# First full two-layer GNN kernel: windowed and scattered edge passes, the tensor-product message, and both residual layer norms

A Trainium2 kernel in raw Bass, reviewed for correctness before it was run.

## The reference

~~~python
import numpy as np
import jax
import jax.numpy as jnp
def _softmax(x, axis=-1):
    return jax.nn.softmax(x, axis=axis)
def _gelu(x):
    return jax.nn.gelu(x, approximate=True)
def _silu(x):
    return jax.nn.silu(x)
def _sigmoid(x):
    return jax.nn.sigmoid(x)
def _layernorm(x, axis=-1, eps=1e-05):
    m = jnp.mean(x, axis=axis, keepdims=True)
    v = jnp.var(x, axis=axis, keepdims=True)
    return (x - m) / jnp.sqrt(v + eps)
def _scatter_add(tgt, idx, src, axis=0):
    return tgt.at[idx].add(src)
def _segment_sum(src, seg, n):
    return jax.ops.segment_sum(src, seg, n)
kernel_name = 'mk_gnn_resnorm_d2_gnn_r8_06acff'
def setup_inputs(seed: int=0):
    np.random.seed(seed)
    _w = jnp.asarray
    def _rec_inputs():
        import jax
        import jax.numpy as jnp
        _gk = jax.random.key(seed)
        x = -0.0005121 + 1.001 * jax.random.normal(jax.random.fold_in(_gk, 1), (12500, 32), jnp.float32)
        src = jax.random.randint(jax.random.fold_in(_gk, 2), (200000,), 0, 12500, jnp.int32)
        dst = jnp.minimum((12500 * jax.random.uniform(jax.random.fold_in(_gk, 3), (200000,)) ** 2.0).astype(jnp.int32), 99999)
        _o = jnp.argsort(dst, stable=True)
        src = src[_o]
        dst = dst[_o]
        edge_attr_4 = 0.00109026 + 0.999989 * jax.random.normal(jax.random.fold_in(_gk, 12), (200000, 4), jnp.float32)
        edge_attr_8 = jax.random.uniform(jax.random.fold_in(_gk, 13), (200000, 8), jnp.float32, 0.0, 1)
        edge_weight = jax.random.uniform(jax.random.fold_in(_gk, 14), (200000,), jnp.float32, 0.0, 1)
        return (x, src, dst, edge_attr_4, edge_attr_8, edge_weight)
    x, src, dst, edge_attr_4, edge_attr_8, edge_weight = _rec_inputs()
    def _L0_gnn_setup():
        import jax, jax.numpy as jnp
        import numpy as np
        N_NODES = 12500
        N_EDGES = 200000
        D_FEAT = 32
        key = jax.random.key(seed)
        k1, k2, k3, k4 = jax.random.split(key, 4)
        features = jax.random.normal(k1, (N_NODES, D_FEAT), dtype=jnp.float32)
        row = jax.random.randint(k2, (N_EDGES,), 0, N_NODES, dtype=jnp.int32)
        col = jax.random.randint(k3, (N_EDGES,), 0, N_NODES, dtype=jnp.int32)
        edge_weight = jax.random.uniform(k4, (N_EDGES,), dtype=jnp.float32)
        return {'features': features, 'row': row, 'col': col, 'edge_weight': edge_weight}
    _L0_gnn_all = _L0_gnn_setup()
    _L0_gnn_in = {k: v for k, v in _L0_gnn_all.items() if k in ()}
    del _L0_gnn_all
    def _L1_gnn_setup():
        import jax, jax.numpy as jnp
        import numpy as np
        MUL = 8
        INV_SQRT3 = float(1.0 / np.sqrt(3.0))
        A_SCALAR = float(np.sqrt(1.0 / 128.0))
        A_VECTOR = float(np.sqrt(3.0 / 128.0))
        SQRT2 = float(np.sqrt(2.0))
        N_NODES, N_EDGES, NUM_BASIS, HIDDEN = (6250, 100000, 8, 256)
        WEIGHT_NUMEL = 4 * MUL * MUL
        k = jax.random.split(jax.random.key(seed), 7)
        node_features = jax.random.normal(k[0], (N_NODES, 4 * MUL), jnp.float32)
        edge_src = jax.random.randint(k[1], (N_EDGES,), 0, N_NODES)
        edge_dst = jax.random.randint(k[2], (N_EDGES,), 0, N_NODES)
        edge_sh = jax.random.normal(k[3], (N_EDGES, 4), jnp.float32)
        edge_scalars = jax.random.uniform(k[4], (N_EDGES, NUM_BASIS), jnp.float32)
        fc_w1 = jax.random.normal(k[5], (NUM_BASIS, HIDDEN), jnp.float32)
        fc_w2 = jax.random.normal(k[6], (HIDDEN, WEIGHT_NUMEL), jnp.float32)
        return dict(node_features=node_features, edge_src=edge_src, edge_dst=edge_dst, edge_sh=edge_sh, edge_scalars=edge_scalars, fc_w1=fc_w1, fc_w2=fc_w2)
    _L1_gnn_all = _L1_gnn_setup()
    _L1_gnn_in = {k: v for k, v in _L1_gnn_all.items() if k in ('fc_w1', 'fc_w2')}
    del _L1_gnn_all
    return {'x': x, 'src': src, 'dst': dst, 'edge_attr_4': edge_attr_4, 'edge_attr_8': edge_attr_8, 'edge_weight': edge_weight, 'L1_gnn_fc_w1': _L1_gnn_in['fc_w1'], 'L1_gnn_fc_w2': _L1_gnn_in['fc_w2']}
def reference(x, src, dst, edge_attr_4, edge_attr_8, edge_weight, L1_gnn_fc_w1, L1_gnn_fc_w2):
    import jax
    import jax.numpy as jnp
    def _L0_gnn_ref(features, row, col, edge_weight):
        import jax, jax.numpy as jnp
        import numpy as np
        N_NODES = 12500
        N_EDGES = 200000
        D_FEAT = 32
        gathered = features[col] * edge_weight[:, None]
        out = jax.ops.segment_sum(gathered, row, num_segments=N_NODES)
        return out
    def _L1_gnn_ref(node_features, edge_src, edge_dst, edge_sh, edge_scalars, fc_w1, fc_w2):
        import jax, jax.numpy as jnp
        import numpy as np
        MUL = 8
        INV_SQRT3 = float(1.0 / np.sqrt(3.0))
        A_SCALAR = float(np.sqrt(1.0 / 128.0))
        A_VECTOR = float(np.sqrt(3.0 / 128.0))
        SQRT2 = float(np.sqrt(2.0))
        N_NODES, N_EDGES, NUM_BASIS, HIDDEN = (6250, 100000, 8, 256)
        WEIGHT_NUMEL = 4 * MUL * MUL
        N = node_features.shape[0]
        E = edge_src.shape[0]
        h = jax.nn.relu(edge_scalars @ (fc_w1 * (1.0 / np.sqrt(NUM_BASIS)))) * SQRT2
        w = (h @ (fc_w2 * (1.0 / np.sqrt(HIDDEN)))).reshape(E, 4, MUL, MUL)
        x = node_features[edge_src]
        s1 = x[:, :MUL]
        v1 = x[:, MUL:].reshape(E, MUL, 3)
        s2 = edge_sh[:, 0]
        v2 = edge_sh[:, 1:4]
        out_s = A_SCALAR * (jnp.einsum('eu,euw->ew', s1 * s2[:, None], w[:, 0]) + INV_SQRT3 * jnp.einsum('eui,ei,euw->ew', v1, v2, w[:, 1]))
        out_v = A_VECTOR * INV_SQRT3 * (jnp.einsum('eu,euw,ei->ewi', s1, w[:, 2], v2) + jnp.einsum('eui,euw->ewi', v1 * s2[:, None, None], w[:, 3]))
        edge_features = jnp.concatenate([out_s, out_v.reshape(E, 3 * MUL)], axis=1)
        node_out = jax.ops.segment_sum(edge_features, edge_dst, num_segments=N)
        return node_out * (1.0 / np.sqrt(E / N))
    x = _layernorm(x + _L0_gnn_ref(x, src, dst, edge_weight), axis=-1)
    x = _layernorm(x + _L1_gnn_ref(x, src, dst, edge_attr_4, edge_attr_8, L1_gnn_fc_w1, L1_gnn_fc_w2), axis=-1)
    return x
_drawn_inputs = setup_inputs
def setup_inputs(seed=0):
    import zlib
    import numpy as np
    out = dict(_drawn_inputs(seed))
    spreads = {}
    factors = {}
    for name, (base, spread) in spreads.items():
        noise = np.random.default_rng([zlib.crc32(name.encode()), seed]).standard_normal(out[name].shape)
        drawn = base * np.exp(spread * noise) if base else spread * noise
        out[name] = jnp.asarray(drawn.astype(out[name].dtype))
    for name, factor in factors.items():
        out[name] = (out[name] * factor).astype(out[name].dtype)
    return out
~~~

## The kernel

A first version; none has passed the check yet.

The kernel runs both graph layers on one core with hand-written semaphores, 512 edges per step over 392 steps. Layer 0 exploits the sorted `dst`: it picks source rows from a 128-row window with a one-hot matmul, merges duplicate targets with an equality matmul, and scatter-adds into four DRAM tables. Layer 1 gathers rows by `src`, builds the edge weights with a three-way bf16 split of the first matmul, forms the tensor product on the Vector engine and sums into a sliding window. A flag computed on chip chooses this path or a general one when a block of edges spans more than one window.

~~~python
from contextlib import ExitStack
import concourse.bass as bass
from concourse import mybir
F32 = mybir.dt.float32
BF16 = mybir.dt.bfloat16
I32 = mybir.dt.int32
ALU = mybir.AluOpType
ACT = mybir.ActivationFunctionType
AX_X = mybir.AxisListType.X
P = 128
N, E, D = 12500, 200000, 32
MUL, BASIS, HID = 8, 8, 256
T = 4
SB = P * T
U = 8
TURNS = -(-E // (SB * U))
NSB = TURNS * U
EP = NSB * SB
NJ = -(-N // P)
NP = P * NJ
ROWS = NP + P
WIN = P
SLOTS = 4
PRIME = 4
EPS = 1e-5
ESCOLS = 8 * EP // P
ESPART = ESCOLS // 8
NSPLIT = 3
KROWS = NSPLIT * NSPLIT * BASIS
CHUNK = 4
def after(s):
    return s + (1 + PRIME)
def spread(ap, axis, count):
    ap = ap.unsqueeze(axis)
    shape = list(ap.shape)
    shape[axis] = count
    return ap.to_broadcast(shape)
def gnn_kernel(nc, x, src, dst, first, weight, sh, es, w1, w2, out):
    tables = [nc.dram_tensor(f"table{t}", [ROWS, D], F32, kind="Internal").ap() for t in range(T)]
    nodes1 = nc.dram_tensor("nodes1", [NP, D], F32, kind="Internal").ap()
    es_split = nc.dram_tensor("es_split", [NSPLIT * BASIS, EP], BF16, kind="Internal").ap()
    ctx = ExitStack()
    with ctx:
        def sb(name, shape, dt=F32):
            return ctx.enter_context(nc.sbuf_tensor(name, shape, dt))
        def sem(name):
            return ctx.enter_context(nc.semaphore(name))
        src_i = sb("src_i", [P, NSB * T], I32)
        dst_i = sb("dst_i", [P, NSB * T], I32)
        first_i = sb("first_i", [P, NSB], I32)
        rel = sb("rel", [P, NSB * T])
        wgt = sb("wgt", [P, NSB * T])
        sh_sb = sb("sh_sb", [P, NSB * T * 4])
        big = sb("big", [P, ROWS])
        x1 = sb("x1", [P, NJ * D])
        work = sb("work", [P, NJ * D])
        stat = sb("stat", [P, 4, NJ])
        iota_sb = sb("iota_sb", [P, P])
        tri = sb("tri", [P, P])
        ident = sb("ident", [P, P])
        identb = sb("identb", [P, P], BF16)
        onescol = sb("onescol", [P, 1])
        zeros = sb("zeros", [P, ROWS // P * D])
        trash = sb("trash", [P, 1])
        eps = sb("eps", [P, 1])
        ext = sb("ext", [P, 8])
        flag_i = sb("flag_i", [1, 1], I32)
        w1s = sb("w1s", [KROWS, 6, HID])
        w1p = sb("w1p", [KROWS, NSPLIT, HID], BF16)
        w1m = sb("w1m", [KROWS, NSPLIT])
        w1k = sb("w1k", [KROWS, HID], BF16)
        w2s = sb("w2s", [P, 2, HID])
        keyf = sb("keyf", [P, 2, T])
        oh_b = sb("oh_b", [P, 2, T, WIN], BF16)
        oht = sb("oht", [P, 2, T, P])
        oh = sb("oh", [P, 2, T, WIN])
        same = sb("same", [P, 2, T, P])
        junk = sb("junk", [P, P])
        dup = sb("dup", [P, 2, 3, T])
        xwin = sb("xwin", [P, SLOTS, D])
        msg = sb("msg", [P, 2, T, D])
        comb = sb("comb", [P, SLOTS, T, D])
        sidx = sb("sidx", [P, SLOTS, T], I32)
        gidx = sb("gidx", [P, SLOTS, T], I32)
        gat = sb("gat", [P, SLOTS, T, D])
        hs = sb("hs", [KROWS, 2, CHUNK * SB], BF16)
        hT = sb("hT", [P, 2, 2, SB])
        vv = sb("vv", [P, T, MUL, 3])
        vdot = sb("vdot", [P, T, MUL])
        prod_s = sb("prod_s", [P, T, MUL, 2 * MUL])
        prod_b = sb("prod_b", [P, T, MUL, MUL])
        prod_v = sb("prod_v", [P, 3, T, MUL, MUL])
        side = sb("side", [P, T, 4, MUL])
        ps_w = ctx.enter_context(nc.psum_tensor("ps_w", [P, 4, 512], F32))
        ps_h = ctx.enter_context(nc.psum_tensor("ps_h", [P, 2, 512], F32))
        ps_d = ctx.enter_context(nc.psum_tensor("ps_d", [P, 512], F32))
        ps_a = ctx.enter_context(nc.psum_tensor("ps_a", [P, 512], F32))
        es_f = big[:, 0:ESPART]
        es_r = big[:, ESPART:2 * ESPART]
        es_b = [big[:, (4 + m) * ESPART // 2:(5 + m) * ESPART // 2].bitcast(BF16) for m in range(NSPLIT)]
        iota_ps = ps_d[:, 0:P]
        red = ps_d[:, P:P + T * 6 * MUL].rearrange("p (t c w) -> p t c w", t=T, c=6)
        oht_ps = ps_w[:, 0, 0:SB // 2].bitcast(BF16).rearrange("p (t e) -> p t e", t=T)
        x_ps = ps_w[:, 1, 0:T * D].rearrange("p (t f) -> p t f", t=T)
        key_ps0 = ps_w[:, 2, :].rearrange("p (t e) -> p t e", t=T)
        comb_ps0 = ps_w[:, 3, 0:T * D].rearrange("p (t f) -> p t f", t=T)
        key_ps1 = ps_a[:, :].rearrange("p (t e) -> p t e", t=T)
        comb_ps1 = ps_a[:, 0:T * D].rearrange("p (t f) -> p t f", t=T)
        s_edges, s_w, s_sh, s_wload, s_init = map(sem, ("s_edges", "s_w", "s_sh", "s_wload", "s_init"))
        s_const, s_iotab, s_zero, s_step, s_flag, s_flagps = map(
            sem, ("s_const", "s_iotab", "s_zero", "s_step", "s_flag", "s_flagps"))
        s_w1k, s_w2, s_link, s_ext = sem("s_w1k"), sem("s_w2"), sem("s_link"), sem("s_ext")
        s_es, s_esa, s_esb, s_esr, s_esc, s_esout = map(
            sem, ("s_es", "s_esa", "s_esb", "s_esr", "s_esc", "s_esout"))
        s_tab = sem("s_tab")
        s_x1out, s_out = sem("s_x1out"), sem("s_out")
        s_turned, s_turned_read = sem("s_turned"), sem("s_turned_read")
        s_landed = [sem(f"s_landed{n}") for n in range(2)]
        s_centred = [sem(f"s_centred{n}") for n in range(2)]
        s_squared = [sem(f"s_squared{n}") for n in range(2)]
        s_summed = [sem(f"s_summed{n}") for n in range(2)]
        s_std = [sem(f"s_std{n}") for n in range(2)]
        s_normed = [sem(f"s_normed{n}") for n in range(2)]
        def layer_sems(n):
            return {name: sem(f"{name}{n}") for name in (
                "keyf", "oh", "oht_ps", "oht", "key_ps", "same", "key_free", "sidx", "x_ps",
                "msg", "comb_ps", "comb", "retired", "gidx", "hps0", "hps1", "ht0", "ht1",
                "w_ps", "w_free", "pre", "dot", "ps", "pv", "pb", "rs", "rv", "rb", "scaled",
                "cross", "outer", "acc", "added")}
        L = [layer_sems(0), layer_sems(1)]
        s_xwin = [sem(f"s_xwin{q}") for q in range(SLOTS)]
        s_gat = [[sem(f"s_gat{n}_{q}") for q in range(SLOTS)] for n in range(2)]
        s_scat = [[sem(f"s_scat{n}_{t}") for t in range(T)] for n in range(2)]
        s_hs = [sem(f"s_hs{b}") for b in range(2)]
        block = ctx.enter_context(nc.Block())
        def sweep(eng, step):
            with eng.Fori(0, TURNS - 1) as i:
                for k in range(U):
                    step(i * U + k, k, i, lambda d: True)
            for k in range(U):
                step((TURNS - 1) * U + k, k, TURNS - 1, lambda d: k + d < U)
        def uses(i, k):
            return i * (U // SLOTS) + k // SLOTS
        def both(eng, program):
            eng.wait_ge(s_flag, 1)
            flag = eng.value_load(flag_i[0:1, 0:1], min_val=0, max_val=1)
            with eng.If(flag == 0):
                program(True)
            with eng.Else():
                program(False)
        @block.sync
        def _(eng):
            eng.dma_start(dst_i[:, :], dst).then_inc(s_edges, 16)
            eng.dma_start(first_i[:, :], first).then_inc(s_edges, 16)
            eng.dma_start(src_i[:, :], src).then_inc(s_edges, 16)
            eng.dma_start(wgt[:, :], weight).then_inc(s_w, 16)
            for q in range(NSPLIT * NSPLIT):
                eng.dma_start(w1s[q * BASIS:(q + 1) * BASIS, 0, :], w1).then_inc(s_wload, 16)
            eng.dma_start(w2s[:, :, :], w2.rearrange("(c p) n -> p c n", c=2)).then_inc(s_wload, 16)
            eng.dma_start(sh_sb[:, :], sh).then_inc(s_sh, 16)
            eng.dma_start(tables[0].rearrange("(p r) f -> p (r f)", p=P),
                          x.rearrange("(p r) f -> p (r f)", p=P)).then_inc(s_init, 16)
            eng.wait_ge(s_zero, 1)
            for t in range(1, T):
                eng.dma_start(tables[t].rearrange("(p r) f -> p (r f)", p=P), zeros[:, :]).then_inc(s_init, 16)
            es_out = es_split.rearrange("(m r) (c n) -> m (r c) n", m=NSPLIT, c=P // BASIS)
            es_in = es.rearrange("r (c n) -> (r c) n", c=P // BASIS)
            for q in range(8):
                if q:
                    eng.wait_ge(s_esout, 48 * q)
                eng.dma_start(es_f, es_in[:, q * ESPART:(q + 1) * ESPART]).then_inc(s_es, 16)
                eng.wait_ge(s_esc, q + 1)
                for m in range(NSPLIT):
                    eng.dma_start(es_out[m, :, q * ESPART:(q + 1) * ESPART], es_b[m]).then_inc(s_esout, 16)
            def load_tables():
                for t in range(T):
                    eng.dma_start(big[:, t * NJ * D:(t + 1) * NJ * D],
                                  tables[t][0:NP, :].rearrange("(p r) f -> p (r f)", p=P)).then_inc(s_tab, 16)
            def program(fast):
                if fast:
                    def window(s, k, i, more):
                        base = eng.value_load(first_i[0:1, bass.ds(s, 1)], min_val=0, max_val=N - 1)
                        eng.wait_ge(L[0]["x_ps"], after(s - SLOTS))
                        eng.dma_start(xwin[:, k % SLOTS, :], x[bass.ds(base, WIN), :]).then_inc(s_xwin[k % SLOTS], 16)
                    eng.wait_ge(s_edges, 48)
                    sweep(eng, window)
                eng.wait_ge(s_esout, 48 * 8)
                eng.wait_ge(s_landed[0], 1)
                load_tables()
                eng.wait_ge(s_normed[0], 1)
                eng.dma_start(nodes1.rearrange("(p r) f -> p (r f)", p=P), x1[:, :]).then_inc(s_x1out, 16)
                if not fast:
                    eng.wait_ge(s_tab, 16 * T)
                    for t in range(T):
                        eng.dma_start(tables[t].rearrange("(p r) f -> p (r f)", p=P), zeros[:, :]).then_inc(s_init, 16)
                def scalars(s, k, i, more):
                    if k % CHUNK:
                        return
                    eng.wait_ge(L[1]["hps1"], after(s - CHUNK - 1))
                    b = k // CHUNK
                    for m in range(NSPLIT):
                        eng.dma_start(hs[m * NSPLIT * BASIS:(m + 1) * NSPLIT * BASIS, b, :],
                                      es_split[:, bass.ds(s * SB, CHUNK * SB)]).then_inc(s_hs[b], 16)
                sweep(eng, scalars)
                if not fast:
                    eng.wait_ge(s_landed[1], 1)
                    load_tables()
                eng.wait_ge(s_normed[1], 1)
                eng.dma_start(out.rearrange("(p r) f -> p (r f)", p=P), work[:, :]).then_inc(s_out, 16)
                eng.wait_ge(s_x1out, 16)
                eng.wait_ge(s_out, 16)
            both(eng, program)
        @block.gpsimd
        def _(eng):
            nc.gpsimd.memset(zeros[:, :], 0.0).then_inc(s_zero, 1)
            nc.gpsimd.iota(iota_sb[:, :], pattern=[[1, P]], base=0, channel_multiplier=0,
                           allow_small_or_imprecise_dtypes=True).then_inc(s_const, 1)
            nc.gpsimd.iota(trash[:, :], pattern=[[0, 1]], base=NP, channel_multiplier=1,
                           allow_small_or_imprecise_dtypes=True).then_inc(s_const, 1)
            nc.gpsimd.memset(eps[:, :], EPS).then_inc(s_const, 1)
            nc.gpsimd.memset(onescol[:, :], 1.0).then_inc(s_const, 1)
            nc.gpsimd.memset(tri[:, :], 1.0).then_inc(s_const, 1)
            nc.gpsimd.memset(ident[:, :], 0.0).then_inc(s_const, 1)
            nc.gpsimd.memset(identb[:, :], 0.0).then_inc(s_const, 1)
            nc.gpsimd.memset(w1m[:, :], 1.0).then_inc(s_const, 1)
            eng.wait_ge(s_const, 8)
            nc.gpsimd.affine_select(out=tri[:, :], in_=tri[:, :], compare_op=ALU.is_gt, fill=0.0,
                                    base=0, pattern=[[-1, P]], channel_multiplier=1).then_inc(s_const, 1)
            for m in (ident, identb):
                nc.gpsimd.affine_select(out=m[:, :], in_=m[:, :], compare_op=ALU.not_equal, fill=1.0,
                                        base=0, pattern=[[-1, P]], channel_multiplier=1).then_inc(s_const, 1)
            nc.gpsimd.affine_select(out=w1m[:, :], in_=w1m[:, :], compare_op=ALU.is_ge, fill=0.0,
                                    base=0, pattern=[[-NSPLIT * BASIS, NSPLIT]],
                                    channel_multiplier=1).then_inc(s_const, 1)
            eng.wait_ge(s_const, 12)
            nc.gpsimd.affine_select(out=w1m[:, :], in_=w1m[:, :], compare_op=ALU.is_ge, fill=0.0,
                                    base=NSPLIT * BASIS - 1, pattern=[[NSPLIT * BASIS, NSPLIT]],
                                    channel_multiplier=-1).then_inc(s_const, 1)
            def gather(n, s, k, i, table):
                q = k % SLOTS
                eng.wait_ge(L[n]["gidx"], after(s))
                eng.wait_ge(L[n]["msg" if n == 0 else "pv"], after(s - SLOTS))
                for t in range(T):
                    nc.gpsimd.indirect_dma_start(
                        out=gat[:, q, t, :], out_offset=None, in_=table,
                        in_offset=bass.IndirectOffsetOnAxis(ap=gidx[:, q, t:t + 1], axis=0),
                    ).then_inc(s_gat[n][q], 16)
            def scatter(n, s, k, i):
                q = k % SLOTS
                eng.wait_ge(L[n]["comb"], after(s))
                eng.wait_ge(L[n]["sidx"], after(s))
                for t in range(T):
                    eng.wait_ge(s_scat[n][t], s * 16)
                    nc.gpsimd.indirect_dma_start(
                        out=tables[t], out_offset=bass.IndirectOffsetOnAxis(ap=sidx[:, q, t:t + 1], axis=0),
                        in_=comb[:, q, t, :], in_offset=None, compute_op=ALU.add,
                    ).then_inc(s_scat[n][t], 16)
                eng.sem_inc(L[n]["retired"], 1)
            def program(fast):
                eng.wait_ge(s_init, 16 * T)
                eng.sem_inc(L[0]["retired"], PRIME)
                if fast:
                    sweep(eng, lambda s, k, i, more: scatter(0, s, k, i))
                else:
                    for k in range(2):
                        gather(0, k, k, 0, x)
                    def step(s, k, i, more):
                        if more(2):
                            gather(0, s + 2, k + 2, i, x)
                        scatter(0, s, k, i)
                    sweep(eng, step)
                for t in range(T):
                    eng.wait_ge(s_scat[0][t], NSB * 16)
                eng.sem_inc(s_landed[0], 1)
                eng.wait_ge(s_x1out, 16)
                if fast:
                    sweep(eng, lambda s, k, i, more: gather(1, s, k, i, nodes1))
                else:
                    eng.wait_ge(s_init, 32 * T)
                    eng.sem_inc(L[1]["retired"], PRIME)
                    for k in range(2):
                        gather(1, k, k, 0, nodes1)
                    def step(s, k, i, more):
                        if more(2):
                            gather(1, s + 2, k + 2, i, nodes1)
                        scatter(1, s, k, i)
                    sweep(eng, step)
                    for t in range(T):
                        eng.wait_ge(s_scat[1][t], NSB * 16)
                    eng.sem_inc(s_landed[1], 1)
            both(eng, program)
        @block.scalar
        def _(eng):
            eng.wait_ge(s_const, 13)
            nc.scalar.activation(iota_ps, iota_sb[:, :], ACT.Copy).then_inc(s_iotab, 1)
            for q in range(8):
                eng.wait_ge(s_es, 16 * (q + 1))
                nc.scalar.activation(es_b[0], es_f, ACT.Copy).then_inc(s_esa, 1)
                eng.wait_ge(s_esr, q + 1)
                nc.scalar.activation(es_b[1], es_r, ACT.Copy).then_inc(s_esb, 1)
            def index(n, s, k, i, ids):
                eng.wait_ge(s_gat[n][k % SLOTS], uses(i, k) * 16 * T)
                nc.scalar.activation(gidx[:, k % SLOTS, :], ids[:, bass.ds(s * T, T)], ACT.Copy)\
                    .then_inc(L[n]["gidx"], 1)
            def one_hot_out(s, k):
                eng.wait_ge(L[0]["oht_ps"], after(s))
                nc.scalar.activation(oht[:, k % 2, :, :], oht_ps, ACT.Copy).then_inc(L[0]["oht"], 1)
            def comb_out(n, s, k):
                eng.wait_ge(L[n]["comb_ps"], after(s))
                eng.wait_ge(L[n]["retired"], s + (PRIME - 2))
                nc.scalar.activation(comb[:, k % SLOTS, :, :], comb_ps0 if n == 0 else comb_ps1, ACT.Copy)\
                    .then_inc(L[n]["comb"], 1)
            def hidden(s, k):
                for c in range(2):
                    eng.wait_ge(L[1][f"hps{c}"], after(s))
                    nc.scalar.activation(hT[:, k % 2, c, :], ps_h[:, c, :], ACT.Relu,
                                         scale=(2.0 / BASIS) ** 0.5).then_inc(L[1][f"ht{c}"], 1)
            def norm(n):
                eng.wait_ge(s_centred[n], 1)
                nc.scalar.activation(big[:, 0:NJ * D], work[:, :], ACT.Square).then_inc(s_squared[n], 1)
                eng.wait_ge(s_summed[n], 1)
                nc.scalar.activation(stat[:, 2, :], stat[:, 1, :], ACT.Sqrt, bias=eps[:, :],
                                     scale=1.0 / D).then_inc(s_std[n], 1)
            def program(fast):
                eng.sem_inc(L[0]["comb"], PRIME)
                eng.sem_inc(L[0]["oht"], PRIME)
                eng.sem_inc(L[0]["gidx"], PRIME)
                eng.sem_inc(L[1]["gidx"], PRIME)
                eng.sem_inc(L[1]["comb"], PRIME)
                eng.sem_inc(L[1]["ht0"], PRIME)
                eng.sem_inc(L[1]["ht1"], PRIME)
                eng.wait_ge(s_edges, 48)
                if fast:
                    one_hot_out(0, 0)
                else:
                    for k in range(3):
                        index(0, k, k, 0, dst_i)
                def step0(s, k, i, more):
                    if not fast and more(3):
                        index(0, s + 3, k + 3, i, dst_i)
                    if fast and more(1):
                        one_hot_out(s + 1, k + 1)
                    comb_out(0, s, k)
                sweep(eng, step0)
                norm(0)
                for k in range(3):
                    index(1, k, k, 0, src_i)
                for k in range(2):
                    hidden(k, k)
                def step1(s, k, i, more):
                    if more(3):
                        index(1, s + 3, k + 3, i, src_i)
                    if more(2):
                        hidden(s + 2, k + 2)
                    if not fast:
                        comb_out(1, s, k)
                sweep(eng, step1)
                norm(1)
            both(eng, program)
        @block.tensor
        def _(eng):
            eng.wait_ge(s_const, 13)
            eng.wait_ge(s_step, 4)
            nc.tensor.matmul(ps_a[0:1, 0:1], ext[:, 4:5], onescol[:, :], start=True, stop=True).then_inc(s_flagps, 1)
            def one_hot_turn(s, k):
                eng.wait_ge(L[0]["oh"], after(s))
                eng.wait_ge(L[0]["oht"], after(s - 1))
                for t in range(T):
                    last = nc.tensor.transpose(oht_ps[:, t, :], oh_b[:, k % 2, t, :], identb[:, :])
                last.then_inc(L[0]["oht_ps"], 1)
            def keys(n, s, k):
                eng.wait_ge(L[n]["keyf"], after(s))
                eng.wait_ge(L[n]["key_free"], after(s - 1))
                if n == 1:
                    eng.wait_ge(L[1]["comb"], after(s - 1))
                for t in range(T):
                    last = nc.tensor.transpose((key_ps0 if n == 0 else key_ps1)[:, t, :],
                                               keyf[:, k % 2, t:t + 1].to_broadcast([P, P]), ident[:, :])
                last.then_inc(L[n]["key_ps"], 1)
            def pick(s, k, i):
                eng.wait_ge(L[0]["oht"], after(s))
                eng.wait_ge(s_xwin[k % SLOTS], uses(i, k) * 16 + 16)
                eng.wait_ge(L[0]["msg"], after(s - 1))
                for t in range(T):
                    last = nc.tensor.matmul(x_ps[:, t, :], oht[:, k % 2, t, :], xwin[:, k % SLOTS, :],
                                            start=True, stop=True)
                last.then_inc(L[0]["x_ps"], 1)
            def combine(n, s, k):
                eng.wait_ge(L[n]["msg"], after(s))
                eng.wait_ge(L[n]["same"], after(s))
                eng.wait_ge(L[n]["comb"], after(s - 1))
                if n == 1:
                    eng.wait_ge(L[1]["key_free"], after(s))
                for t in range(T):
                    last = nc.tensor.matmul((comb_ps0 if n == 0 else comb_ps1)[:, t, :],
                                            same[:, k % 2, t, :], msg[:, k % 2, t, :], start=True, stop=True)
                last.then_inc(L[n]["comb_ps"], 1)
            def hidden(s, k, i):
                b = k // CHUNK % 2
                if k % CHUNK == 0:
                    eng.wait_ge(s_hs[b], (i + k // U) * (16 * NSPLIT) + 16 * NSPLIT)
                for c in range(2):
                    eng.wait_ge(L[1][f"ht{c}"], after(s - 1))
                    nc.tensor.matmul(ps_h[:, c, :], w1k[:, c * P:(c + 1) * P],
                                     hs[:, b, k % CHUNK * SB:(k % CHUNK + 1) * SB], start=True, stop=True)\
                        .then_inc(L[1][f"hps{c}"], 1)
            def weights(s, k):
                for c in range(2):
                    eng.wait_ge(L[1][f"ht{c}"], after(s))
                eng.wait_ge(L[1]["pb"], after(s - 2))
                for t in range(T):
                    at = 2 * (k % 2) + t // 2
                    for c in range(2):
                        last = nc.tensor.matmul(ps_w[:, at, t % 2 * HID:(t % 2 + 1) * HID],
                                                hT[:, k % 2, c, t * P:(t + 1) * P], w2s[:, c, :],
                                                start=(c == 0), stop=(c == 1))
                last.then_inc(L[1]["w_ps"], 1)
            def window_sum(s, k):
                eng.wait_ge(L[1]["msg"], after(s))
                eng.wait_ge(L[1]["added"], after(s - 1))
                for t in range(T):
                    last = nc.tensor.matmul(ps_a[0:D, 0:WIN], msg[:, k % 2, t, :], oh[:, k % 2, t, :],
                                            start=(t == 0), stop=(t == T - 1))
                last.then_inc(L[1]["acc"], 1)
            def program(fast):
                for name in ("oht_ps", "key_ps", "x_ps", "comb_ps"):
                    eng.sem_inc(L[0][name], PRIME)
                for name in ("hps0", "hps1", "w_ps", "acc", "key_ps", "comb_ps"):
                    eng.sem_inc(L[1][name], PRIME)
                if fast:
                    one_hot_turn(0, 0)
                keys(0, 0, 0)
                def step0(s, k, i, more):
                    if more(1):
                        if fast:
                            one_hot_turn(s + 1, k + 1)
                        keys(0, s + 1, k + 1)
                    if fast:
                        pick(s, k, i)
                    combine(0, s, k)
                sweep(eng, step0)
                eng.wait_ge(s_w1k, 1)
                eng.wait_ge(s_w2, 1)
                eng.wait_ge(s_normed[0], 1)
                hidden(0, 0, 0)
                hidden(1, 1, 0)
                weights(0, 0)
                def step1(s, k, i, more):
                    if more(2):
                        hidden(s + 2, k + 2, i)
                    if more(1):
                        weights(s + 1, k + 1)
                    if fast:
                        window_sum(s, k)
                    else:
                        keys(1, s, k)
                        combine(1, s, k)
                sweep(eng, step1)
                if fast:
                    eng.wait_ge(L[1]["added"], after(NSB - 1))
                    eng.wait_ge(L[1]["pb"], after(NSB - 1))
                    acc_v = big[0:D, 0:NP].rearrange("f (p j) -> f j p", j=NJ)
                    for j in range(NJ):
                        if j % 16 == 0 and j >= 64:
                            eng.wait_ge(s_turned_read, j // 16 - 3)
                        last = nc.tensor.transpose(ps_w[:, j // 16 % 4, j % 16 * D:(j % 16 + 1) * D],
                                                   acc_v[:, j, :], ident[0:D, 0:D])
                        if j % 16 == 15 or j == NJ - 1:
                            last.then_inc(s_turned, 1)
            both(eng, program)
        @block.vector
        def _(eng):
            V = nc.vector
            eng.wait_ge(s_edges, 48)
            rel_v = rel[:, :].rearrange("p (s t) -> p s t", t=T)
            V.tensor_tensor(rel_v, dst_i[:, :].rearrange("p (s t) -> p s t", t=T),
                            spread(first_i[:, :], 2, T), ALU.subtract).then_inc(s_step, 1)
            eng.wait_ge(s_step, 1)
            V.tensor_reduce(ext[:, 0:1], rel[:, :], AX_X, ALU.max).then_inc(s_step, 1)
            V.tensor_reduce(ext[:, 1:2], rel[:, :], AX_X, ALU.min).then_inc(s_step, 1)
            eng.wait_ge(s_step, 3)
            V.tensor_scalar(ext[:, 2:3], ext[:, 0:1], WIN - 0.5, None, ALU.is_gt).then_inc(s_ext, 1)
            V.tensor_scalar(ext[:, 3:4], ext[:, 1:2], -0.5, None, ALU.is_lt).then_inc(s_ext, 1)
            eng.wait_ge(s_ext, 2)
            V.tensor_tensor(ext[:, 4:5], ext[:, 2:3], ext[:, 3:4], ALU.add).then_inc(s_step, 1)
            eng.wait_ge(s_flagps, 1)
            V.tensor_scalar(flag_i[:, :], ps_a[0:1, 0:1], 0.5, None, ALU.is_gt).then_inc(s_flag, 1)
            eng.wait_ge(s_wload, 16 * 10)
            eng.wait_ge(s_const, 13)
            w = lambda j: w1s[:, j, :]
            chain = [0]
            def link(ins):
                chain[0] += 1
                ins.then_inc(s_link, 1)
                eng.wait_ge(s_link, chain[0])
            link(V.tensor_copy(w1p[:, 0, :], w(0)))
            link(V.tensor_tensor(w(1), w(0), w1p[:, 0, :], ALU.subtract))
            link(V.tensor_copy(w1p[:, 1, :], w(1)))
            link(V.tensor_tensor(w(2), w(1), w1p[:, 1, :], ALU.subtract))
            link(V.tensor_copy(w1p[:, 2, :], w(2)))
            link(V.tensor_scalar(w(3), w1p[:, 0, :], w1m[:, 0:1], None, ALU.mult))
            link(V.scalar_tensor_tensor(w(4), w1p[:, 1, :], w1m[:, 1:2], w(3), ALU.mult, ALU.add))
            V.scalar_tensor_tensor(w1k[:, :], w1p[:, 2, :], w1m[:, 2:3], w(4), ALU.mult, ALU.add)\
                .then_inc(s_w1k, 1)
            scale = (1.0 / HID ** 0.5) * (1.0 / 128.0) ** 0.5 / (E / N) ** 0.5
            link(V.tensor_scalar(w2s[:, :, :], w2s[:, :, :], scale, None, ALU.mult))
            V.tensor_scalar(w2s[:, :, 2 * MUL * MUL:3 * MUL * MUL], w2s[:, :, 2 * MUL * MUL:3 * MUL * MUL],
                            1.0 / 3.0 ** 0.5, None, ALU.mult).then_inc(s_w2, 1)
            for q in range(8):
                eng.wait_ge(s_esa, q + 1)
                V.tensor_tensor(es_r, es_f, es_b[0], ALU.subtract).then_inc(s_esr, 1)
                eng.wait_ge(s_esb, q + 1)
                V.tensor_tensor(es_b[2], es_r, es_b[1], ALU.subtract).then_inc(s_esc, 1)
            def key_cast(n, s, k, ids):
                V.tensor_copy(keyf[:, k % 2, :], ids[:, bass.ds(s * T, T)]).then_inc(L[n]["keyf"], 1)
            def one_hot(n, s, k):
                V.tensor_tensor((oh_b if n == 0 else oh)[:, k % 2, :, :], spread(iota_ps, 1, T),
                                spread(rel[:, bass.ds(s * T, T)], 2, WIN), ALU.is_equal)\
                    .then_inc(L[n]["oh"], 1)
            def dedupe(n, s, k):
                b = k % 2
                key_ps = key_ps0 if n == 0 else key_ps1
                eng.wait_ge(L[n]["keyf"], after(s))
                eng.wait_ge(L[n]["key_ps"], after(s))
                eng.wait_ge(L[n]["comb"], after(s - 2))
                V.tensor_tensor(same[:, b, :, :], key_ps, spread(keyf[:, b, :], 2, P), ALU.is_equal)\
                    .then_inc(L[n]["same"], 1)
                for t in range(T):
                    last = V.scalar_tensor_tensor(junk[:, :], key_ps[:, t, :], keyf[:, b, t:t + 1], tri[:, :],
                                                  ALU.is_equal, ALU.mult, accum_out=dup[:, b, 0, t:t + 1])
                last.then_inc(L[n]["key_free"], 1)
                V.tensor_scalar(dup[:, b, 1, :], keyf[:, b, :], -1.0, trash[:, :], ALU.mult, ALU.add)\
                    .then_inc(L[n]["scaled"], 1)
                eng.wait_ge(L[n]["key_free"], after(s))
                eng.wait_ge(L[n]["scaled"], after(s * 2))
                V.scalar_tensor_tensor(dup[:, b, 2, :], dup[:, b, 0, :], 0.5, dup[:, b, 1, :],
                                       ALU.is_gt, ALU.mult).then_inc(L[n]["scaled"], 1)
                eng.wait_ge(L[n]["scaled"], after(s * 2 + 1))
                eng.wait_ge(L[n]["retired"], s + (PRIME - 2))
                V.tensor_tensor(sidx[:, k % SLOTS, :], dup[:, b, 2, :], keyf[:, b, :], ALU.add)\
                    .then_inc(L[n]["sidx"], 1)
            def message(s, k, i, fast):
                if fast:
                    eng.wait_ge(L[0]["x_ps"], after(s))
                    rows = x_ps
                else:
                    eng.wait_ge(s_gat[0][k % SLOTS], uses(i, k) * 16 * T + 16 * T)
                    rows = gat[:, k % SLOTS, :, :]
                V.tensor_tensor(msg[:, k % 2, :, :], rows, spread(wgt[:, bass.ds(s * T, T)], 2, D), ALU.mult)\
                    .then_inc(L[0]["msg"], 1)
            def turned(n, s, k):
                key_cast(n, s, k, src_i)
            def sh_at(s):
                return sh_sb[:, bass.ds(s * (4 * T), 4 * T)].rearrange("p (t c) -> p t c", t=T)
            def pre(s, k, i):
                q = k % SLOTS
                eng.wait_ge(s_gat[1][q], uses(i, k) * 16 * T + 16 * T)
                V.tensor_tensor(vv[:, :, :, :], gat[:, q, :, MUL:D].rearrange("p t (u i) -> p t u i", i=3),
                                spread(sh_at(s)[:, :, 1:4], 2, MUL), ALU.mult).then_inc(L[1]["pre"], 1)
            def tensor_product(s, k):
                q = k % SLOTS
                wv = ps_w[:, 2 * (k % 2):2 * (k % 2) + 2, :].rearrange("p b (t n) -> p (b t) n", t=2)
                m2 = MUL * MUL
                eng.wait_ge(L[1]["w_ps"], after(s))
                V.tensor_tensor(prod_s[:, :, :, :], wv[:, :, 0:2 * m2].rearrange("p t (u w) -> p t u w", u=MUL),
                                spread(gat[:, q, :, 0:MUL], 3, 2 * MUL), ALU.mult).then_inc(L[1]["ps"], 1)
                eng.wait_ge(L[1]["pre"], after(s))
                V.tensor_reduce(vdot[:, :, :], vv[:, :, :, :], AX_X, ALU.add).then_inc(L[1]["dot"], 1)
                vec = gat[:, q, :, MUL:D].rearrange("p t (u i) -> p t u i", i=3)
                for c in range(3):
                    last = V.tensor_tensor(prod_v[:, c, :, :, :],
                                           wv[:, :, 3 * m2:4 * m2].rearrange("p t (u w) -> p t u w", u=MUL),
                                           spread(vec[:, :, :, c], 3, MUL), ALU.mult)
                last.then_inc(L[1]["pv"], 1)
                eng.wait_ge(L[1]["dot"], after(s))
                V.tensor_tensor(prod_b[:, :, :, :], wv[:, :, 2 * m2:3 * m2].rearrange("p t (u w) -> p t u w", u=MUL),
                                spread(vdot[:, :, :], 3, MUL), ALU.mult).then_inc(L[1]["pb"], 1)
                eng.wait_ge(L[1]["ps"], after(s))
                for c, at in ((0, 0), (1, 4)):
                    last = V.tensor_reduce(red[:, :, at, :],
                                           prod_s[:, :, :, c * MUL:(c + 1) * MUL].rearrange("p t u w -> p t w u"),
                                           AX_X, ALU.add)
                last.then_inc(L[1]["rs"], 1)
                eng.wait_ge(L[1]["pv"], after(s))
                for c in range(3):
                    last = V.tensor_reduce(red[:, :, 1 + c, :],
                                           prod_v[:, c, :, :, :].rearrange("p t u w -> p t w u"), AX_X, ALU.add)
                last.then_inc(L[1]["rv"], 1)
                eng.wait_ge(L[1]["pb"], after(s))
                V.tensor_reduce(side[:, :, 0, :], prod_b[:, :, :, :].rearrange("p t u w -> p t w u"),
                                AX_X, ALU.add).then_inc(L[1]["rb"], 1)
                eng.wait_ge(L[1]["rs"], after(s))
                V.tensor_tensor(side[:, :, 1:4, :], spread(red[:, :, 4, :], 2, 3),
                                spread(sh_at(s)[:, :, 1:4], 3, MUL), ALU.mult).then_inc(L[1]["cross"], 1)
                eng.wait_ge(L[1]["rv"], after(s))
                V.tensor_tensor(red[:, :, 0:4, :], red[:, :, 0:4, :], spread(spread(sh_at(s)[:, :, 0], 2, 4), 3, MUL),
                                ALU.mult).then_inc(L[1]["outer"], 1)
                eng.wait_ge(L[1]["cross"], after(s))
                eng.wait_ge(L[1]["outer"], after(s))
                eng.wait_ge(L[1]["rb"], after(s))
                V.tensor_tensor(msg[:, k % 2, :, :].rearrange("p t (c w) -> p t c w", c=4),
                                red[:, :, 0:4, :], side[:, :, :, :], ALU.add).then_inc(L[1]["msg"], 1)
            def add_window(s, k):
                base = eng.value_load(first_i[0:1, bass.ds(s, 1)], min_val=0, max_val=N - 1)
                eng.wait_ge(L[1]["acc"], after(s))
                eng.wait_ge(L[1]["added"], after(s - 1))
                V.tensor_tensor(big[0:D, bass.ds(base, WIN)], ps_a[0:D, 0:WIN], big[0:D, bass.ds(base, WIN)],
                                ALU.add).then_inc(L[1]["added"], 1)
            def table_sum():
                for t in range(1, T):
                    V.tensor_tensor(work[:, :], big[:, 0:NJ * D] if t == 1 else work[:, :],
                                    big[:, t * NJ * D:(t + 1) * NJ * D], ALU.add).then_inc(s_link, 1)
                    chain[0] += 1
                    eng.wait_ge(s_link, chain[0])
            def norm(n, dest):
                zv = work[:, :].rearrange("p (j f) -> p j f", f=D)
                link(V.tensor_reduce(stat[:, 0, :], zv, AX_X, ALU.add))
                link(V.tensor_scalar(stat[:, 3, :], stat[:, 0, :], -1.0 / D, None, ALU.mult))
                V.tensor_tensor(zv, zv, spread(stat[:, 3, :], 2, D), ALU.add).then_inc(s_centred[n], 1)
                eng.wait_ge(s_squared[n], 1)
                V.tensor_reduce(stat[:, 1, :], big[:, 0:NJ * D].rearrange("p (j f) -> p j f", f=D),
                                AX_X, ALU.add).then_inc(s_summed[n], 1)
                eng.wait_ge(s_std[n], 1)
                link(V.reciprocal(stat[:, 3, :], stat[:, 2, :]))
                V.tensor_tensor(dest[:, :].rearrange("p (j f) -> p j f", f=D), zv,
                                spread(stat[:, 3, :], 2, D), ALU.mult).then_inc(s_normed[n], 1)
            def program(fast):
                saved = chain[0]
                for name in ("keyf", "oh", "same", "key_free", "scaled", "sidx", "msg"):
                    eng.sem_inc(L[0][name], PRIME)
                for name in ("keyf", "oh", "same", "key_free", "scaled", "sidx", "msg", "pre", "dot", "ps",
                             "pv", "pb", "rs", "rv", "rb", "cross", "outer", "added"):
                    eng.sem_inc(L[1][name], PRIME)
                eng.wait_ge(s_iotab, 1)
                eng.wait_ge(s_w, 16)
                key_cast(0, 0, 0, src_i)
                if fast:
                    one_hot(0, 0, 0)
                dedupe(0, 0, 0)
                def step0(s, k, i, more):
                    if more(1):
                        key_cast(0, s + 1, k + 1, src_i)
                        if fast:
                            one_hot(0, s + 1, k + 1)
                        dedupe(0, s + 1, k + 1)
                    message(s, k, i, fast)
                sweep(eng, step0)
                eng.wait_ge(s_tab, 16 * T)
                table_sum()
                norm(0, x1)
                if fast:
                    link(V.memset(big[0:D, :], 0.0))
                eng.wait_ge(s_sh, 16)
                def step1(s, k, i, more, head=False):
                    if fast:
                        one_hot(1, s, k)
                    else:
                        key_cast(1, s, k, dst_i)
                        dedupe(1, s, k)
                    pre(s, k, i)
                    tensor_product(s, k)
                    if fast:
                        add_window(s, k)
                sweep(eng, step1)
                if fast:
                    for g in range(-(-NJ // 16)):
                        eng.wait_ge(s_turned, g + 1)
                        j0, j1 = 16 * g, min(NJ, 16 * g + 16)
                        part = ps_w[:, g % 4, 0:(j1 - j0) * D].rearrange("p (j f) -> p j f", f=D)
                        last = add_nodes(j0, j1, part)
                        last.then_inc(s_turned_read, 1)
                else:
                    eng.wait_ge(s_tab, 32 * T)
                    table_sum()
                    link(V.tensor_copy(big[:, 0:NJ * D], work[:, :]))
                    link(add_nodes(0, NJ, big[:, 0:NJ * D].rearrange("p (j f) -> p j f", f=D)))
                norm(1, work)
                chain[0] = saved
            def add_nodes(j0, j1, part):
                xv = x1[:, j0 * D:j1 * D].rearrange("p (j f) -> p j f", f=D)
                wv = work[:, j0 * D:j1 * D].rearrange("p (j f) -> p j f", f=D)
                V.tensor_tensor(wv[:, :, 0:MUL], xv[:, :, 0:MUL], part[:, :, 0:MUL], ALU.add)
                return V.tensor_tensor(wv[:, :, MUL:D].rearrange("p j (w i) -> p j w i", i=3),
                                       xv[:, :, MUL:D].rearrange("p j (w i) -> p j w i", i=3),
                                       part[:, :, MUL:D].rearrange("p j (i w) -> p j w i", i=3), ALU.add)
            both(eng, program)
def kernel(x, src, dst, edge_attr_4, edge_attr_8, edge_weight, L1_gnn_fc_w1, L1_gnn_fc_w2):
    import numpy as np
    import concourse.bacc as bacc
    from concourse.bass_utils import run_bass_kernel_spmd
    def edges(a, how="constant"):
        a = np.pad(np.asarray(a), [(0, EP - E)] + [(0, 0)] * (a.ndim - 1), mode=how)
        return a.reshape(NSB, P, T, -1)
    def on_partitions(a):
        return np.ascontiguousarray(a.transpose(1, 0, 2, 3).reshape(P, -1))
    targets = edges(dst, "edge")
    w2 = np.asarray(L1_gnn_fc_w2).reshape(HID, 4, MUL, MUL)
    w2 = np.concatenate([w2[:, 0:3:2].transpose(0, 2, 1, 3).reshape(HID, -1),
                         w2[:, 1].reshape(HID, -1), w2[:, 3].reshape(HID, -1)], axis=1)
    arrays = {
        "x": np.pad(np.asarray(x), [(0, ROWS - N), (0, 0)]),
        "src": on_partitions(edges(src)),
        "dst": on_partitions(targets),
        "first": np.ascontiguousarray(np.broadcast_to(targets[:, 0, 0, 0], (P, NSB))),
        "weight": on_partitions(edges(edge_weight)),
        "sh": on_partitions(edges(edge_attr_4)),
        "es": np.ascontiguousarray(edges(edge_attr_8).transpose(3, 0, 2, 1).reshape(BASIS, EP)),
        "w1": np.ascontiguousarray(L1_gnn_fc_w1),
        "w2": np.ascontiguousarray(w2),
    }
    nc = bacc.Bacc("TRN2", target_bir_lowering=False, num_devices=1)
    args = [nc.dram_tensor(name, a.shape, mybir.dt.from_np(a.dtype), kind="ExternalInput").ap()
            for name, a in arrays.items()]
    out = nc.dram_tensor("out", (NP, D), F32, kind="ExternalOutput").ap()
    gnn_kernel(nc, *args, out)
    r = run_bass_kernel_spmd(nc, [arrays], core_ids=[0])
    return r.results[0]["out"][0:N]
~~~

## The check

The check is the build for the chip, then a run in the instruction-level simulator with its race detector on. The run must end, and the outputs must be finite and agree with the reference within bounds. The ways it can end:

A. it passes
B. a data race: two accesses to the same memory (SBUF, PSUM or DRAM) that nothing orders, a PSUM bank conflict among them
C. a semaphore race: a wait that different increments can meet, or an increment or clear that is not ordered with a wait and can change what the wait sees
D. deadlock or hang: instructions wait on each other for ever, whether the build finds the cycle, the simulator stops, or the run times out
E. NaN or inf turns up in an output or on the way
F. wrong values: finite, but they differ from the reference by more than the check allows
G. a read of memory that was never written or still holds another tile's data, or an access out of bounds
H. the build refuses the kernel: no space, an operand or instruction that the hardware rules do not allow, or a check of the builder such as low-precision accumulation
I. the chip stops the program with an error

## The review, before the run

**Path taken.** `dst` is 12500·u² sorted, so 512 edges span at most about 64 nodes, below `WIN` = 128. The flag is 0 and the run takes `program(True)`.

**Space.** SBUF sums to about 198,000 bytes per partition, under the roughly 208 KiB usable. PSUM is 4+2+1+1 = 8 banks. About 126 semaphores are named. Safe.

**Primes.** Each primed semaphore starts at 4 and `after(s)` is s+5, so `after(s-1)` at s=0 is met by the prime alone. Every primed name waited on in the fast path is primed by the engine that later increments it.

**Layer 0 buffers.**
- `oht_ps`, `x_ps`, `key_ps0` and `comb_ps0` sit in separate banks. Rewrites wait on `oht`, `msg`, `key_free` and `comb` of step s-1.
- `same` waits for `comb` of s-2. `oh_b` is covered by `x_ps` through `message`.
- `comb` and `sidx` slots: `retired >= s+2` means scatter s-3 was issued, so scatter s-4 had landed. This matches four slots.
- Each table has one scatter in flight (`s_scat[n][t], s * 16`), and indices are unique after the trash-row trick.

**Layer 1 buffers.**
- `gat` is released by `pv`, its last reader. `gidx` waits for `uses*64`.
- `hs` is released by `hps1` of s-5, and its waits need all 48 counts.
- `hT` is safe because `hidden(s+2)` follows `weights(s)` on the Tensor engine.
- `ps_w` halves wait on `pb` of s-2. `ps_a` alternates through `acc` and `added`.
- The final turn has 7 groups over 4 banks; `s_turned_read >= j//16-3` is the right count.

No wait cycle appears in either sweep.

**Layout and numerics.** The `w2` column order, the 1/√3 on columns 128–191, the 0.5 scale in the relu, and the `(i w)` to `(w i)` reorder all match the reference. The nine-term bf16 product is close to fp32. `dup` relies on `accum_out` being a sum, which the code cannot settle.

**Same-engine reads after writes.** The Trainium skill's page "VectorE: DVE Perf Modes" says that the drain between Vector instructions does not make a read of the previous result safe; it needs a semaphore. The code follows this nearly everywhere: `link(...)`, `s_step`, `s_ext`, `keyf`, `scaled`, `pre`, `dot`, `rs`, `rv`, `rb`, `cross`, `outer`, `added`. Only reuse without a true dependence, such as rewriting `junk`, goes without a wait.

**Least trusted place: the end of the fast Vector program.** Each group writes a slice of `work`:

`last = add_nodes(j0, j1, part)` / `last.then_inc(s_turned_read, 1)`

The loop then falls into `norm(1, work)`, whose first instruction is `link(V.tensor_reduce(stat[:, 0, :], zv, AX_X, ALU.add))`. That reads all of `work`. The Vector engine never waits on `s_turned_read`; `link` waits only after the reduction.

An indirect order exists for some groups. Vector waits for `s_turned` = 7, and before group 6 the Tensor engine waits for `s_turned_read >= 3`. This covers groups 0 to 2. Groups 3 to 6, columns 48·32 to 98·32 of `work`, have no completion wait before the reduction reads them. The last group is written by the instruction immediately before that read.

The slow branch wraps the same call: `link(add_nodes(0, NJ, ...))`. Layer 0 reaches `norm(0, x1)` through `table_sum()`, which waits after each add. So the fast layer-1 entry to `norm` is the only one without a wait. A race detector that asks for a semaphore on Vector read-after-write should report `work` here, late in the run. If it accepts program order within the engine, the kernel probably passes.

Chances: A 0.20, B 0.60, C 0.03, D 0.04, E 0.01, F 0.04, G 0.02, H 0.05, I 0.01.

Forecast: B.

## The result

The version failed with a data race.

~~~text
RaceCondition: Single-core race (core 0)
WRITE(junk) without proper synchronization with prior op WRITE(junk) which is DVE instruction #37, but this WRITE is only synchronized with DVE instructions through #35.
Prior Instruction I-5033 : DVE TensorScalarPtr out=[dt.float32@junk_set:[[128, 128], [1, 128]], dt.float32@dup_set:[[24, 128], [1, 1]]] in=[dt.float32@ps_w_set+1024:[[2048, 128], [1, 128]], dt.float32@keyf_set:[[8, 128], [1, 1]], dt.float32@tri_set:[[128, 128], [1, 128]]] op0=AluOpType.is_equal reverse0=False op1=AluOpType.mult reverse1=False apply_transpose=False is_tensor_scalar_addr=False is_scalar_tensor_tensor=True is_tensor_tensor_scan=False negate_second_output=False 
Current Instruction I-5034 : DVE TensorScalarPtr out=[dt.float32@junk_set:[[128, 128], [1, 128]], dt.float32@dup_set+1:[[24, 128], [1, 1]]] in=[dt.float32@ps_w_set+1152:[[2048, 128], [1, 128]], dt.float32@keyf_set+1:[[8, 128], [1, 1]], dt.float32@tri_set:[[128, 128], [1, 128]]] op0=AluOpType.is_equal reverse0=False op1=AluOpType.mult reverse1=False apply_transpose=False is_tensor_scalar_addr=False is_scalar_tensor_tensor=True is_tensor_tensor_scan=False negate_second_output=False 
~~~

## The repair

A later version passed the same check. Against the failing version:

~~~diff
--- before.py
+++ after.py
@@ -75,7 +75,7 @@
         oht = sb("oht", [P, 2, T, P])
         oh = sb("oh", [P, 2, T, WIN])
         same = sb("same", [P, 2, T, P])
-        junk = sb("junk", [P, P])
+        junk = sb("junk", [P, T, P])
         dup = sb("dup", [P, 2, 3, T])
         xwin = sb("xwin", [P, SLOTS, D])
         msg = sb("msg", [P, 2, T, D])
@@ -126,7 +126,7 @@
                 "keyf", "oh", "oht_ps", "oht", "key_ps", "same", "key_free", "sidx", "x_ps",
                 "msg", "comb_ps", "comb", "retired", "gidx", "hps0", "hps1", "ht0", "ht1",
                 "w_ps", "w_free", "pre", "dot", "ps", "pv", "pb", "rs", "rv", "rb", "scaled",
-                "cross", "outer", "acc", "added")}
+                "cross", "outer", "asked", "acc", "added")}
         L = [layer_sems(0), layer_sems(1)]
         s_xwin = [sem(f"s_xwin{q}") for q in range(SLOTS)]
         s_gat = [[sem(f"s_gat{n}_{q}") for q in range(SLOTS)] for n in range(2)]
@@ -240,6 +240,7 @@
                 q = k % SLOTS
                 eng.wait_ge(L[n]["gidx"], after(s))
                 eng.wait_ge(L[n]["msg" if n == 0 else "pv"], after(s - SLOTS))
+                eng.sem_inc(L[n]["asked"], 1)
                 for t in range(T):
                     nc.gpsimd.indirect_dma_start(
                         out=gat[:, q, t, :], out_offset=None, in_=table,
@@ -251,14 +252,14 @@
                 eng.wait_ge(L[n]["sidx"], after(s))
                 for t in range(T):
                     eng.wait_ge(s_scat[n][t], s * 16)
+                    eng.sem_inc(L[n]["retired"], 1)
                     nc.gpsimd.indirect_dma_start(
                         out=tables[t], out_offset=bass.IndirectOffsetOnAxis(ap=sidx[:, q, t:t + 1], axis=0),
                         in_=comb[:, q, t, :], in_offset=None, compute_op=ALU.add,
                     ).then_inc(s_scat[n][t], 16)
-                eng.sem_inc(L[n]["retired"], 1)
             def program(fast):
                 eng.wait_ge(s_init, 16 * T)
-                eng.sem_inc(L[0]["retired"], PRIME)
+                eng.sem_inc(L[0]["retired"], 2 * T)
                 if fast:
                     sweep(eng, lambda s, k, i, more: scatter(0, s, k, i))
                 else:
@@ -277,7 +278,7 @@
                     sweep(eng, lambda s, k, i, more: gather(1, s, k, i, nodes1))
                 else:
                     eng.wait_ge(s_init, 32 * T)
-                    eng.sem_inc(L[1]["retired"], PRIME)
+                    eng.sem_inc(L[1]["retired"], 2 * T)
                     for k in range(2):
                         gather(1, k, k, 0, nodes1)
                     def step(s, k, i, more):
@@ -307,7 +308,7 @@
                 nc.scalar.activation(oht[:, k % 2, :, :], oht_ps, ACT.Copy).then_inc(L[0]["oht"], 1)
             def comb_out(n, s, k):
                 eng.wait_ge(L[n]["comb_ps"], after(s))
-                eng.wait_ge(L[n]["retired"], s + (PRIME - 2))
+                eng.wait_ge(L[n]["retired"], s * T)
                 nc.scalar.activation(comb[:, k % SLOTS, :, :], comb_ps0 if n == 0 else comb_ps1, ACT.Copy)\
                     .then_inc(L[n]["comb"], 1)
             def hidden(s, k):
@@ -526,7 +527,7 @@
                 V.tensor_tensor(same[:, b, :, :], key_ps, spread(keyf[:, b, :], 2, P), ALU.is_equal)\
                     .then_inc(L[n]["same"], 1)
                 for t in range(T):
-                    last = V.scalar_tensor_tensor(junk[:, :], key_ps[:, t, :], keyf[:, b, t:t + 1], tri[:, :],
+                    last = V.scalar_tensor_tensor(junk[:, t, :], key_ps[:, t, :], keyf[:, b, t:t + 1], tri[:, :],
                                                   ALU.is_equal, ALU.mult, accum_out=dup[:, b, 0, t:t + 1])
                 last.then_inc(L[n]["key_free"], 1)
                 V.tensor_scalar(dup[:, b, 1, :], keyf[:, b, :], -1.0, trash[:, :], ALU.mult, ALU.add)\
@@ -536,7 +537,7 @@
                 V.scalar_tensor_tensor(dup[:, b, 2, :], dup[:, b, 0, :], 0.5, dup[:, b, 1, :],
                                        ALU.is_gt, ALU.mult).then_inc(L[n]["scaled"], 1)
                 eng.wait_ge(L[n]["scaled"], after(s * 2 + 1))
-                eng.wait_ge(L[n]["retired"], s + (PRIME - 2))
+                eng.wait_ge(L[n]["retired"], s * T)
                 V.tensor_tensor(sidx[:, k % SLOTS, :], dup[:, b, 2, :], keyf[:, b, :], ALU.add)\
                     .then_inc(L[n]["sidx"], 1)
             def message(s, k, i, fast):
@@ -669,6 +670,7 @@
                         part = ps_w[:, g % 4, 0:(j1 - j0) * D].rearrange("p (j f) -> p j f", f=D)
                         last = add_nodes(j0, j1, part)
                         last.then_inc(s_turned_read, 1)
+                    eng.wait_ge(s_turned_read, -(-NJ // 16))
                 else:
                     eng.wait_ge(s_tab, 32 * T)
                     table_sum()
~~~

## Which parts matter

Each of these was run through the same check:

- the repair without its part at lines 129 to 243 (from `"cross", "outer", "acc", "added")}`) of the failing version: passed the check
- the repair without its part at lines 280 to 280 (from `eng.sem_inc(L[1]["retired"], PRIME)`) of the failing version: passed the check
- only the part of the repair at lines 78 to 78 (from `junk = sb("junk", [P, P])`) of the failing version: was refused by the build ("AssertionError: scalar_tensor_tensor free size mismatch: AP[0] has 512 elements per partition, AP[1] has 128 elements per partition /   line 686, in _: both(eng, program) /   line 148, in both: program(True)")
- only the part of the repair at lines 310 to 529 (from `eng.wait_ge(L[n]["retired"], s + (PRIME - 2))`) of the failing version: was refused by the build ("IndexError: too many indices for AP: access pattern is 2-dimensional, but 3 were indexed /   line 686, in _: both(eng, program) /   line 148, in both: program(True)")
- the repair without its part at lines 78 to 78 (from `junk = sb("junk", [P, P])`) of the failing version: was refused by the build ("IndexError: too many indices for AP: access pattern is 2-dimensional, but 3 were indexed /   line 688, in _: both(eng, program) /   line 148, in both: program(True)")
- the repair without its part at lines 254 to 261 (from `nc.gpsimd.indirect_dma_start(`) of the failing version: deadlocked ("DeadlockException: Deadlock detected! / simulate(): machine quiescent with 6 timeline(s) still parked — deadlock: /   core 0 I-3367: parked on SemWait { wait: SyncWait { sync_type: semaphore, id: 147, ant_name: Some("msg0"), wait_mode: sem_ge_reg, wait_value: None, wait_reg: Some("PE_tmp_3306") }, receive_overhead_ns: 12 }")

## Why

**The cause.** `dedupe` runs this line once for each of the four values of `t`:

`last = V.scalar_tensor_tensor(junk[:, :], key_ps[:, t, :], keyf[:, b, t:t + 1], tri[:, :],`

The wanted result goes to `accum_out=dup[:, b, 0, t:t + 1]`, a different column for each `t`. The full-size output goes every time to the same `junk` tile, allocated by `junk = sb("junk", [P, P])`. No wait stands between the four instructions; only the last one carries an increment, `last.then_inc(L[n]["key_free"], 1)`. So four Vector instructions write the same bytes, and only program order on the engine separates them. The checker does not accept that as an order.

**The numbers in the message.** Count the Vector instructions in code order, leaving out semaphore and register operations.
- Seven build `rel` and the flag, ten prepare `w1k` and `w2s`, and sixteen split `es`, which makes 33.
- `key_cast(0, 0, 0, src_i)` is #34 and `one_hot(0, 0, 0)` is #35.
- The `same` comparison is #36, and the `t` = 0 pass over `junk` is #37.

The message's prior instruction writes `dup_set` at offset 0 and reads `ps_w_set+1024`, which is bank 2, `key_ps0`, at `t` = 0. The current one writes `dup_set+1` and reads `ps_w_set+1152`, so it is `t` = 1.

The limit "through #35" also follows. Vector's last useful wait is on `key_ps`. The Tensor engine raises it in `keys(0, 0, 0)`, after `one_hot_turn(0, 0)` has waited for `oh`, which #35 increments. Nothing later than #35 is known complete when `t` = 1 writes. The race is in the first `dedupe` of the fast path.

From one step to the next `junk` is ordered: each `dedupe` waits for `key_free`, `after(s)`, before it ends. Only the four writes inside one call are open.

**What removes it.** The repair makes the tile `[P, T, P]` and writes `junk[:, t, :]`, so the four outputs no longer overlap. Either half without the other is refused by the build: 512 elements against 128, or three indices on a two-dimensional pattern. The pair must go in together. No run isolates the pair; taking it alone as the smallest cure for this message is not run. Nothing reads `junk`, so the change removes a real overlap that carried no value.

**The other lines.**
- `asked` is incremented and never awaited; the repair passes without it.
- The new priming of `L[1]["retired"]` sits in the slow branch; the repair passes without it.
- The new `retired` protocol counts four per step. The repair without lines 254 to 261 mixes the old counts with the new waits and deadlocks. In Vector code, `dedupe` for step 2 comes before `message` for step 1. It waits for `retired >= 8`. The old scheme gives 4 plus one per scattered step, and scatter 1 needs `comb` of step 1, which needs that later message. So `retired` stands at 5. The Tensor engine parks on `msg0`, as printed. This shows that the protocol's parts belong together, not that the old protocol was faulty.
- `eng.wait_ge(s_turned_read, -(-NJ // 16))` orders the last writes of `work` before `norm(1, work)` reads them. It has no part in the printed message.

**Not settled.** No run keeps the old `retired` scheme whole with `junk` repaired, and none drops only the `s_turned_read` wait. Whether either would have failed next is open.

## On a chip

Harm from this overlap is unlikely on a chip: in the code shown `junk` is only ever written, and the sums that matter go to separate columns of `dup`. This rests on the code alone; no chip run is shown.

## The review in hindsight

The letter was right but the place was not. The review looked straight at the faulty line and cleared it: "Only reuse without a true dependence, such as rewriting `junk`, goes without a wait." It assumed that the check objects on one engine only to a read after a write, and did not ask whether two overlapping writes also need an order.

Two facts in the code point to the place, once same-engine writes are taken to need an order: `junk[:, :]` is the output in a loop over `t`, and only `last` gets an increment, so no wait can separate the passes. Reading in execution order would also have put this ahead of `norm(1, work)`, since `dedupe(0, 0, 0)` runs before the first sweep and the named read comes at the kernel's end.

The missing wait before `norm(1, work)` was argued correctly from the counts, and the repair adds a wait exactly there, but no run shows it failing. The doubt about `accum_out` did not matter in this check: the repaired version keeps it and passes, though a pass does not show that it is a sum rather than, say, a maximum.

## What to carry to other kernels

With hand-written semaphores, list write-after-write pairs on the same engine as well as reads after writes. A scratch output that nobody reads still counts for this race detector when two Vector instructions write the same bytes of it with no wait or explicit drain between them. Give each instruction of an unrolled group its own slice, and change allocation and use together. When a semaphore's increments per step change, check its priming and every wait against the new count: a mismatch can deadlock, as in the run above, or let a wait pass too early.
